# Multi-head attention and an iterative coupled feed-forward block over a batch

A Trainium2 kernel in raw Bass, and a series of changes to it. Each change is traced through the code, then its result is given.

Five engine queues are filled by Python generators and each runs in the order filled; every `wait` names a counter value that an earlier `do` returned. For each batch, `project_qk` normalises tokens and splits Q and K into three bf16 parts, and `lay_rows` spreads these by DMA into `q_rows` and `k_rows`. `maxima` computes row maxima through `q_pad_max` and `max_ps`, and `lay_maxima` appends the negated maxima as extra rows of `q_rows`, so the exponentials in `attention_steps` are shifted by them. Small matmul jobs share PSUM banks through `misc_job` and the marks in `st[bank]`, while output projection and normalisation of neighbouring batches are interleaved with attention, and the three `coupling` cycles of the previous batch follow each batch's attention, interleaved with `maxima`.

## The inputs

The reference program's inputs, by name, type and shape:

~~~text
L0_attn_x: float32 [16, 1024, 256]
L0_attn_Wq: float32 [128, 128]
L0_attn_Wk: float32 [128, 128]
L0_attn_Wv: float32 [128, 128]
L0_attn_Wo: float32 [256, 128]
L0_attn_bo: float32 [256]
L0_ffn_cn_w1: float32 [256, 256]
L0_ffn_cn_b1: float32 [256]
L0_ffn_cn_w2: float32 [256, 128]
L0_ffn_cn_b2: float32 [128]
L0_ffn_cn_w3: float32 [128, 64]
L0_ffn_cn_b3: float32 [64]
L0_ffn_cn_w4: float32 [64, 1]
L0_ffn_cn_b4: float32 [1]
L0_ffn_gc_w1: float32 [256, 128]
L0_ffn_gc_b1: float32 [128]
L0_ffn_gc_w2: float32 [128, 64]
L0_ffn_gc_b2: float32 [64]
L0_ffn_gc_w3: float32 [64, 1]
L0_ffn_gc_b3: float32 [1]
L0_ffn_adaptive_range: float32 [1]
~~~

## The kernel

This version passes the check below.

~~~python
from contextlib import ExitStack
import concourse.bass as bass
from concourse import mybir
F32 = mybir.dt.float32
BF16 = mybir.dt.bfloat16
ACT = mybir.ActivationFunctionType
ALU = mybir.AluOpType
AX = mybir.AxisListType
P = 128
BANK = 512
EPS = 1e-5
TWO_ONES = 1.0 + 16256 * 2.0 ** -23
TERMS = [(0, 0), (0, 1), (0, 2), (1, 0), (1, 1), (2, 0)]
class Queue:
    def __init__(self):
        self.items, self.seen, self.last = [], {}, None
    def wait(self, *marks):
        for mark in marks:
            if mark is None:
                continue
            sem, value = mark
            if self.seen.get(id(sem), 0) < value:
                self.seen[id(sem)] = value
                self.items.append(lambda e, s=sem.sem, v=value: e.wait_ge(s, v))
    def do(self, emit, sem=None, by=1):
        if sem is None:
            self.items.append(emit)
            return None
        sem.value += by
        self.items.append(lambda e: emit(e).then_inc(sem.sem, by))
        self.last = (sem, sem.value)
        return self.last
class Counter:
    def __init__(self, sem):
        self.sem, self.value = sem, 0
def attention_ffn_program(nc, a):
    N, S, E = a["x"].shape
    D = E // 2
    H = 16
    DH = D // H
    HP = H // 2
    NT = S // P
    NH = S // BANK
    TPH = BANK // P
    NG = H // 4
    ROWS = DH * len(TERMS)
    MROWS = 3
    SCALE = 1.0 / float(E // H) ** 0.5
    assert (S, E, DH, NH) == (1024, 256, 8, 2)
    x_dram = a["x"].rearrange("n (p t) e -> n p t e", p=P)
    out_dram = a["out"].rearrange("n (p t) e -> n p t e", p=P)
    with ExitStack() as ctx:
        def sb(name, shape, dt=F32):
            return ctx.enter_context(nc.sbuf_tensor(name, shape, dt))
        def counter(name):
            return Counter(ctx.enter_context(nc.semaphore(name)))
        scoresT_ps = ctx.enter_context(nc.psum_tensor("scoresT_ps", [P, 4 * BANK], F32))
        max_ps = ctx.enter_context(nc.psum_tensor("max_ps", [P, 2 * BANK], F32))
        heads_ps = ctx.enter_context(nc.psum_tensor("heads_ps", [P, BANK], F32))
        misc_ps = ctx.enter_context(nc.psum_tensor("misc_ps", [P, BANK], F32))
        XS = 2
        x_in = sb("x_in", [P, NT, E])
        x_sb = sb("x_sb", [P, XS, NT, E])
        q_rows = sb("q_rows", [P, 2, HP, S], BF16)
        k_rows = sb("k_rows", [P, 2, HP, S], BF16)
        q_pad = sb("q_pad", [P, 2, 2, 2, BANK], BF16)
        q_pad_max = sb("q_pad_max", [P, 2, 2, BANK], BF16)
        v_sb = sb("v_sb", [P, 2, NT, H, DH + 2])
        NP = 2
        p_sb = sb("p_sb", [P, NP, 4, BANK])
        couple = sb("couple", [P, 4, BANK])
        headsT = sb("headsT", [P, NH, NG, BANK])
        parts = sb("parts", [P, 2, 3, S], BF16)
        tok = sb("tok", [P, NT, D])
        feat = sb("feat", [P, S])
        y_sb = sb("y_sb", [P, NT, E])
        y_flat = y_sb[:, :, :].rearrange("p t e -> p (t e)")
        proj_sb = [y_flat[:, 0:BANK], y_flat[:, BANK:2 * BANK]]
        rest_sb = [y_flat[:, 2 * BANK:3 * BANK], y_flat[:, 3 * BANK:4 * BANK]]
        state = sb("state", [P, 2, S])
        wq, wk, wv = sb("wq", [P, D]), sb("wk", [P, D]), sb("wv", [P, D])
        wo = sb("wo", [P, E])
        bo = sb("bo", [P, E])
        w1, w2, w3 = sb("w1", [P, 2, E]), sb("w2", [P, 2, D]), sb("w3", [P, D // 2])
        g1, g2 = sb("g1", [P, 2, D]), sb("g2", [P, D // 2])
        b1, b2, b3 = sb("b1", [P, 2]), sb("b2", [P, 1]), sb("b3", [D // 2, 1])
        gb1, gb2 = sb("gb1", [P, 1]), sb("gb2", [D // 2, 1])
        w4, g3 = sb("w4", [D // 2, 1]), sb("g3", [D // 2, 1])
        w4_all, g3_all = sb("w4_all", [D // 2, P]), sb("g3_all", [D // 2, P])
        b4, gb3, ar = sb("b4", [P, 1]), sb("gb3", [P, 1]), sb("ar", [P, 1])
        b4_half, gb3_half = sb("b4_half", [P, 1]), sb("gb3_half", [P, 1])
        ones = sb("ones", [D // 2, P])
        ident = sb("ident", [P, P])
        sign = sb("sign", [P, 1])
        tenth = sb("tenth", [P, 1])
        ar_token = sb("ar_token", [P, 1])
        ar_global = sb("ar_global", [P, 1])
        shift = sb("shift", [P, 1])
        MU = 2 * 2 * TPH
        max_parts = sb("max_parts", [P, 2, 2, MU])
        max_all = sb("max_all", [P, MU])
        max_rest = sb("max_rest", [P, MU])
        max_split = sb("max_split", [P, 2 * 2, MROWS, TPH], BF16)
        neg_rows = sb("neg_rows", [MROWS * MU, P], BF16)
        ident_bf = sb("ident_bf", [P, P], BF16)
        stats = sb("stats", [P, NT, 6])
        moments = sb("moments", [P, NT, 2])
        rstd = sb("rstd", [P, NT])
        offset = sb("offset", [P, NT])
        minus_half = sb("minus_half", [P, NT])
        recip = sb("recip", [P, H])
        sums = sb("sums", [P, 2, NH])
        mean_g = sb("mean_g", [P, 2])
        hg1, hg2, tg = sb("hg1", [P, 1]), sb("hg2", [D // 2, 1]), sb("tg", [P, 1])
        c_w = counter("weights_loaded")
        c_xin = counter("x_in_loaded")
        c_x = [counter(f"x_loaded{i}") for i in range(XS)]
        c_out = [counter(f"out_stored{i}") for i in range(XS)]
        c_rows = [[counter(f"rows_laid{i}_side{s}") for s in range(2)] for i in range(2)]
        c_mrows = counter("max_rows_laid")
        c_set = counter("constants_set")
        c_set_p = counter("constants_pool")
        c_st = counter("scoresT_done")
        c_pv = counter("pv_done")
        c_mm = counter("max_scores_done")
        c_mi = counter("misc_mm_done")
        c_ff = counter("ffn_mm_done")
        c_exp = counter("exp_done")
        c_act = counter("act_misc_done")
        c_red = counter("max_taken")
        c_dve = counter("dve_misc_done")
        c_pool = counter("pool_done")
        c_pad = counter("q_padded")
        pe, act, dve, pool, sp = Queue(), Queue(), Queue(), Queue(), Queue()
        def load(dst, src):
            return sp.do(lambda e: e.dma_start(dst, src), c_w, 16)
        def load_x_in(b, *free):
            sp.wait(*free)
            loaded_in[b] = sp.do(lambda e: e.dma_start(x_in[:, :, :], x_dram[b]), c_xin, 16)
        def load_x(b):
            slot = b % XS
            if b >= XS:
                sp.wait(stored[b - XS])
            loaded[b] = sp.do(lambda e: e.dma_start(x_sb[:, slot, :, :], x_dram[b]), c_x[slot], 16)
        loaded_in, loaded, stored = {}, {}, {}
        load_x_in(0)
        load(wq[:, :], a["wq_t"])
        load(wk[:, :], a["wk_t"])
        load(wv[:, :], a["wv_t"])
        load(wo[:, :], a["wo_t"])
        load(bo[:, :], a["bo"].partition_broadcast(P))
        load(w1[:, :, :], a["w1"].rearrange("(k p) n -> p k n", p=P))
        load(w2[:, :, :], a["w2"].rearrange("(k p) n -> p k n", p=P))
        load(w3[:, :], a["w3"])
        load(w4[:, :], a["w4"])
        load(g1[:, :, :], a["g1"].rearrange("(k p) n -> p k n", p=P))
        load(g2[:, :], a["g2"])
        load(g3[:, :], a["g3"])
        for k in range(2):
            load(b1[:, k:k + 1], a["b1"][k * P:(k + 1) * P].rearrange("(p k) -> p k", k=1))
        load(b2[:, :], a["b2"].rearrange("(p k) -> p k", k=1))
        load(b3[:, :], a["b3"].rearrange("(p k) -> p k", k=1))
        load(gb1[:, :], a["gb1"].rearrange("(p k) -> p k", k=1))
        load(gb2[:, :], a["gb2"].rearrange("(p k) -> p k", k=1))
        load(b4[:, :], a["b4"].partition_broadcast(P))
        load(gb3[:, :], a["gb3"].partition_broadcast(P))
        weights = load(ar[:, :], a["ar"].partition_broadcast(P))
        m = pool.do(lambda e: e.memset(ident[:, :], 0.0), c_set_p)
        pool.wait(m)
        ident_set = pool.do(lambda e: e.affine_select(
            out=ident[:, :], in_=ident[:, :], compare_op=ALU.not_equal, fill=1.0, base=0,
            pattern=[[-1, P]], channel_multiplier=1), c_set_p)
        pool.wait(ident_set)
        pool.do(lambda e: e.tensor_copy(ident_bf[:, :], ident[:, :]), c_set_p)
        m = pool.do(lambda e: e.memset(minus_half[:, :], -0.5), c_set_p)
        m = pool.do(lambda e: e.memset(v_sb[:, :, :, :, DH:DH + 1], 1.0), c_set_p)
        ones_rows = lambda side: k_rows[64 * side + 32:64 * side + 64, :, :, :].rearrange(
            "p s h n -> p (s h n)").bitcast(F32)
        pool.wait(m)
        rows_set = pool.do(lambda e: e.memset(ones_rows(0), TWO_ONES), c_set_p)
        pool.wait(rows_set)
        sp.wait(rows_set)
        pe.wait(ident_set, weights)
        dve.do(lambda e: e.memset(sign[0:D // 2, :], 1.0))
        dve.do(lambda e: e.memset(sign[D // 2:D, :], -1.0))
        dve.do(lambda e: e.memset(q_pad[:, :, :, :, :], 0.0))
        dve.do(lambda e: e.memset(q_pad_max[:, :, :, :], 0.0))
        dve.do(lambda e: e.memset(heads_ps[:, :], 0.0))
        ones_set = dve.do(lambda e: e.memset(ones[:, :], 1.0), c_set)
        def set_rows():
            sp.wait(dve.do(lambda e: e.memset(ones_rows(1), TWO_ONES), c_set))
        def derive_constants():
            dve.wait(ones_set, weights)
            dve.do(lambda e: e.tensor_scalar(w4_all[:, :], ones[:, :], w4[:, 0:1], None, ALU.mult))
            dve.do(lambda e: e.tensor_scalar(g3_all[:, :], ones[:, :], g3[:, 0:1], None, ALU.mult))
            dve.do(lambda e: e.tensor_scalar(b4_half[:, :], b4[:, :], 0.5, None, ALU.mult))
            dve.do(lambda e: e.tensor_scalar(gb3_half[:, :], gb3[:, :], 0.5, None, ALU.mult))
            dve.do(lambda e: e.tensor_scalar(tenth[:, :], sign[:, :], 0.1, None, ALU.mult))
            dve.do(lambda e: e.tensor_scalar(ar_token[:, :], sign[:, :], ar[:, 0:1], 0.3, ALU.mult, ALU.mult))
            derived = dve.do(lambda e: e.tensor_scalar(ar_global[:, :], sign[:, :], ar[:, 0:1], 0.7,
                                                       ALU.mult, ALU.mult), c_set)
            heads_free[0] = derived
            pe.wait(derived, rows_set)
            act.wait(derived)
            pool.wait(derived)
        st = dict(tok=None, feat=None, y=None, state=None, proj=[None, None], rest=[None, None],
                  mom=[(), ()], recip=None, max_split=None, max_split_read=None, neg_rows_read=None)
        st.update({bank: None for bank in range(4)})
        exp_mark, st_mark, pv_mark, heads_evac = {}, {}, {}, {}
        headsT_read = {}
        rows_laid, mrows_laid = {}, {}
        v_ready, v_read = {}, {}
        main_end = {}
        def pause(n):
            for _ in range(n):
                yield
        banks = [misc_ps[:, :], max_ps[:, 0:BANK], max_ps[:, BANK:2 * BANK], heads_ps[:, :]]
        MISC, MAX, HEADS = 0, (1, 2), 3
        rotation = [MISC, *MAX]
        def misc_job(emits):
            rotation.append(rotation.pop(0))
            bank = rotation[-1]
            pe.wait(st[bank])
            for f in emits[:-1]:
                pe.do(lambda e, f=f: f(e, banks[bank]))
            return bank, pe.do(lambda e: emits[-1](e, banks[bank]), c_mi)
        def row_stats(src, ready, blocks=range(NT)):
            of = slice(blocks[0], blocks[-1] + 1)
            dve.wait(ready)
            for half in {t // TPH for t in blocks}:
                dve.wait(*st["mom"][half])
            for t in blocks:
                m = dve.do(lambda e, t=t: e.bn_stats(stats[:, t, :], src(t)), c_dve)
                yield
            dve.wait(m)
            for t in blocks:
                m = dve.do(lambda e, t=t: e.bn_aggr(moments[:, t, :], stats[:, t, :]), c_dve)
            pool.wait(m)
            m = pool.do(lambda e: e.tensor_scalar(rstd[:, of], moments[:, of, 1], EPS, None, ALU.add), c_pool)
            pool.wait(m)
            m = pool.do(lambda e: e.tensor_tensor(rstd[:, of], rstd[:, of], minus_half[:, of], ALU.pow), c_pool)
            m = pool.do(lambda e: e.tensor_scalar(offset[:, of], moments[:, of, 0], -1.0, None, ALU.mult), c_pool)
            pool.wait(m)
            return pool.do(lambda e: e.tensor_tensor(offset[:, of], offset[:, of], rstd[:, of], ALU.mult), c_pool)
        def normalize(dst, src, ready, *free, blocks=range(NT), late=False):
            helper, c_helper, every = (dve, c_dve, 2) if late else (pool, c_pool, 4)
            helper.wait(ready, *free)
            act.wait(ready, *free)
            for t in blocks:
                if t % every == 0:
                    mp = helper.do(lambda e, t=t: e.tensor_scalar(dst(t), src(t), moments[:, t, 0:1], rstd[:, t:t + 1],
                                                                  ALU.subtract, ALU.mult), c_helper)
                else:
                    ma = act.do(lambda e, t=t: e.activation(dst(t), src(t), ACT.Identity, bias=offset[:, t:t + 1],
                                                            scale=rstd[:, t:t + 1]), c_act)
                    yield
            for half in {t // TPH for t in blocks}:
                st["mom"][half] = [mp, ma]
            return [mp, ma]
        def add_to(xb, y, ready, late):
            adder, c_adder = (dve, c_dve) if late else (pool, c_pool)
            adder.wait(*ready)
            return adder.do(lambda e: e.tensor_tensor(xb, xb, y, ALU.add), c_adder)
        def project_qk(b):
            ready = yield from row_stats(lambda t: x_in[:, t, :], loaded_in[b])
            yield from pause(3)
            ready = yield from normalize(lambda t: tok[:, t, :], lambda t: x_in[:, t, 0:D], ready, st["tok"])
            if b + 1 < N:
                load_x_in(b + 1, *ready)
            for h in range(NH):
                pe.wait(*ready)
                bank, m = misc_job([lambda e, ps, t=t: e.transpose(ps[:, t % TPH * P:(t % TPH + 1) * P], tok[:, t, :],
                                                         ident[:, :]) for t in range(h * TPH, (h + 1) * TPH)])
                st["tok"] = m
                act.wait(m, st["feat"])
                st[bank] = feat_ready = act.do(lambda e, ps=banks[bank], h=h: e.activation(
                    feat[:, h * BANK:(h + 1) * BANK], ps[:, :], ACT.Copy), c_act)
                yield from pause(2)
            for i, w in enumerate((wq, wk)):
                for h in range(NH):
                    cols = slice(h * BANK, (h + 1) * BANK)
                    pe.wait(feat_ready)
                    bank, m = misc_job([lambda e, ps, w=w, c=cols: e.matmul(ps[:, :], w[:, :], feat[:, c],
                                                                  start=True, stop=True)])
                    st["feat"] = m
                    hi, mid, lo = (parts[:, i, j, cols] for j in range(3))
                    proj, rest = proj_sb[h], rest_sb[h]
                    act.wait(m, st["proj"][h], st["y"], *rows_laid.get(b - 1, ()))
                    got = act.do(lambda e, ps=banks[bank], proj=proj: e.activation(proj, ps[:, :], ACT.Copy), c_act)
                    st[bank] = got = act.do(lambda e, ps=banks[bank], hi=hi: e.activation(hi, ps[:, :], ACT.Copy), c_act)
                    pool.wait(got, st["rest"][h])
                    m = pool.do(lambda e, hi=hi, proj=proj, rest=rest: e.tensor_tensor(rest, proj, hi, ALU.subtract),
                                c_pool)
                    st["proj"][h] = m
                    yield from pause(3)
                    dve.wait(m)
                    m = dve.do(lambda e, mid=mid, rest=rest: e.tensor_copy(mid, rest), c_dve)
                    pool.wait(m)
                    st["rest"][h] = parts_ready = pool.do(
                        lambda e, mid=mid, lo=lo, rest=rest: e.tensor_tensor(lo, rest, mid, ALU.subtract), c_pool)
                    yield
            st["y"] = parts_ready
            return feat_ready, parts_ready
        def lay_rows(b, parts_ready, *free):
            slot = b % 2
            sp.wait(parts_ready, *free)
            for last, todo in enumerate((((1, 0), (1, 1), (0, 0)), ((0, 1),))):
                for i, side in todo:
                    rows = (q_rows, k_rows)[i]
                    for n, term in enumerate(TERMS):
                        at = 64 * side + DH * n
                        m = sp.do(lambda e, i=i, s=side, at=at, part=term[i], rows=rows: e.dma_start(
                            rows[at:at + DH, slot, :, :], parts[64 * s:64 * s + 64, i, part, :]), c_rows[slot][last],
                            16)
                rows_laid.setdefault(b, []).append(m)
        def project_v(b, feat_ready, *free):
            for h in range(NH):
                pe.wait(feat_ready)
                bank, m = misc_job([lambda e, ps, t=t: e.matmul(ps[:, t % TPH * P:(t % TPH + 1) * P],
                                                      feat[:, t * P:(t + 1) * P], wv[:, :], start=True, stop=True)
                              for t in range(h * TPH, (h + 1) * TPH)])
                st["feat"] = m
                act.wait(m, *free)
                v_ready[b] = st[bank] = act.do(lambda e, ps=banks[bank], h=h: e.activation(
                    v_sb[:, b % 2, h * TPH:(h + 1) * TPH, :, 0:DH],
                    ps[:, :].rearrange("p (t h d) -> p t h d", t=TPH, h=H), ACT.Copy), c_act)
                yield
        def divide_heads(b, h):
            for t in range(h * TPH, (h + 1) * TPH):
                cols = slice(t % TPH * P, (t % TPH + 1) * P)
                pe.wait(heads_evac[b, h])
                bank, m = misc_job([lambda e, ps, g=g, c=cols: e.transpose(ps[:, g * P:(g + 1) * P], headsT[:, h, g, c],
                                                                 ident[:, :]) for g in range(NG)])
                headsT_read[b, h] = m
                by_head = banks[bank][:, :].rearrange("p (h c) -> p h c", h=H)
                dve.wait(m, st["recip"])
                m = dve.do(lambda e, v=by_head: e.reciprocal(recip[:, :], v[:, :, DH]), c_dve)
                dve.wait(m, st["tok"])
                st[bank] = st["recip"] = done = dve.do(lambda e, t=t, v=by_head: e.tensor_tensor(
                    tok[:, t, :].rearrange("p (h d) -> p h d", h=H), v[:, :, 0:DH],
                    recip[:, :].unsqueeze(2).to_broadcast([P, H, DH]), ALU.mult), c_dve)
                divided[b, h] = done
                yield from pause(2)
        divided = {}
        def project_out(b):
            xb = x_sb[:, b % XS, :, :]
            late = b == N - 1
            for h in range(NH):
                pe.wait(divided[b, h])
                bank, m = misc_job([lambda e, ps, t=t: e.transpose(ps[:, t % TPH * P:(t % TPH + 1) * P], tok[:, t, :],
                                                         ident[:, :]) for t in range(h * TPH, (h + 1) * TPH)])
                st["tok"] = m
                act.wait(m, st["feat"])
                st[bank] = feat_ready = act.do(lambda e, ps=banks[bank], h=h: e.activation(
                    feat[:, h * BANK:(h + 1) * BANK], ps[:, :], ACT.Copy), c_act)
                yield from pause(2)
            for t in range(0, NT, 2):
                pe.wait(feat_ready)
                bank, m = misc_job([lambda e, ps, t=t, u=u: e.matmul(ps[:, u * E:(u + 1) * E],
                                                           feat[:, (t + u) * P:(t + u + 1) * P], wo[:, :],
                                                           start=True, stop=True) for u in range(2)])
                st["feat"] = m
                dve.wait(m, st["y"])
                st[bank] = y_ready = dve.do(lambda e, ps=banks[bank], t=t: e.tensor_tensor(
                    y_sb[:, t:t + 2, :], ps[:, :].rearrange("p (u e) -> p u e", u=2),
                    bo[:, :].unsqueeze(1).to_broadcast([P, 2, E]), ALU.add), c_dve)
                yield from pause(2)
            ready = yield from row_stats(lambda t: y_sb[:, t, :], y_ready)
            yield from pause(3)
            ready = yield from normalize(lambda t: y_sb[:, t, :], lambda t: y_sb[:, t, :], ready,
                                         late=late)
            ready = add_to(xb, y_sb[:, :, :], [*ready, loaded[b]], late)
            yield from pause(8)
            ready = yield from row_stats(lambda t: xb[:, t, :], ready)
            yield from pause(3)
            ready = yield from normalize(lambda t: y_sb[:, t, :], lambda t: xb[:, t, :], ready, late=late)
            normalized[b] = ready
        normalized = {}
        def transpose_state(b):
            ready = normalized[b]
            for half in range(2):
                for h in range(NH):
                    pe.wait(*ready)
                    bank, m = misc_job([lambda e, ps, t=t, f=half: e.transpose(
                        ps[:, t % TPH * P:(t % TPH + 1) * P], y_sb[:, t, f * P:(f + 1) * P], ident[:, :])
                        for t in range(h * TPH, (h + 1) * TPH)])
                    st["y"] = m
                    act.wait(m, st["state"], g_read.get(b - 1))
                    st[bank] = state_ready[b] = act.do(lambda e, ps=banks[bank], f=half, h=h: e.activation(
                        state[:, f, h * BANK:(h + 1) * BANK], ps[:, :], ACT.Copy,
                        accum_out=sums[:, f, h:h + 1]), c_act)
                    yield from pause(2)
        state_ready, g_read, updated = {}, {}, {}
        def finish(b, y_sb, last_use, blocks=range(NT)):
            slot, late = b % XS, b >= N - 2
            of = slice(blocks[0], blocks[-1] + 1)
            for t in blocks[::2]:
                pe.wait(*updated[b, t // TPH])
                bank, m = misc_job([lambda e, ps, t=t, u=u, f=f: e.transpose(
                    ps[:, u * E + f * P:u * E + (f + 1) * P], state[:, f, (t + u) * P:(t + u + 1) * P], ident[:, :])
                    for u in range(2) for f in range(2)])
                st["state"] = m
                act.wait(m, *last_use)
                st[bank] = y_ready = act.do(lambda e, ps=banks[bank], t=t: e.activation(
                    y_sb[:, t:t + 2, :], ps[:, :].rearrange("p (u e) -> p u e", u=2), ACT.Copy), c_act)
                yield from pause(2)
            ready = yield from row_stats(lambda t: y_sb[:, t, :], y_ready, blocks)
            yield from pause(3)
            ready = yield from normalize(lambda t: y_sb[:, t, :], lambda t: y_sb[:, t, :], ready, blocks=blocks,
                                         late=late)
            st["y"] = ready = add_to(x_sb[:, slot, of, :], y_sb[:, of, :], ready, late)
            sp.wait(ready)
            stored[b] = sp.do(lambda e: e.dma_start(out_dram[b][:, of, :], x_sb[:, slot, of, :]), c_out[slot], 16)
            yield
        def maxima(b):
            slot = b % 2
            if b == 0:
                rotation[:] = [MISC]
                reduced.update({n: st[bank] for n, bank in enumerate(MAX)})
            sides = [(h, g, side) for h in range(NH) for g in range(NG) for side in range(2)]
            def pad(h, g, side):
                rows = slice(64 * side, 64 * side + ROWS)
                dve.wait(rows_laid[b][side], pad_read.get(side))
                return dve.do(lambda e: e.tensor_copy(
                    q_pad_max[rows, side, :, :], q_rows[rows, slot, 2 * g:2 * g + 2, h * BANK:(h + 1) * BANK]), c_pad)
            ahead = pad(*sides[0])
            for i, (h, g, side) in enumerate(sides):
                ready, u = ahead, (h * NG + g) % 2
                if i + 1 < len(sides):
                    ahead = pad(*sides[i + 1])
                if side == 0:
                    dve.wait(max_parts_read.get(u))
                n = 0
                for two in range(2):
                    for qb in range(TPH):
                        for kh in range(NH):
                            bank = max_ps[:, n % 2 * BANK:(n % 2 + 1) * BANK]
                            pe.wait(ready, reduced.get(n % 2))
                            pad_read[side] = m = pe.do(lambda e, bank=bank, s=side, t=two, q=qb, k=kh, p=2 * g + two:
                                                       e.matmul(bank, q_pad_max[:, s, t, q * P:(q + 1) * P],
                                                                k_rows[:, slot, p, k * BANK:(k + 1) * BANK],
                                                                start=True, stop=True), c_mm)
                            dve.wait(m)
                            col = (side * 2 + two) * TPH + qb
                            reduced[n % 2] = dve.do(lambda e, bank=bank, k=kh, c=col, u=u: e.tensor_reduce(
                                max_parts[:, u, k, c:c + 1], bank, AX.X, ALU.max), c_red)
                            n += 1
                            if side == 1 and n == 2 * TPH * NH:
                                stream["laying"] = lay_maxima(b, h, g, reduced[(n - 1) % 2])
                                next(stream["laying"])
                            yield
        stream = dict(batch=0, units=None, laying=None, count=0)
        def take_maxima(n):
            for _ in range(n):
                if stream["laying"] is not None and next(stream["laying"], "end") == "end":
                    stream["laying"] = None
                b = stream["batch"]
                if stream["units"] is None and b < N and b in rows_laid:
                    stream["units"] = maxima(b)
                if stream["units"] is not None:
                    next(stream["units"])
                    stream["count"] += 1
                    if stream["count"] == (b + 1) * PER_BATCH:
                        stream["units"] = None
                        stream["batch"] += 1
        PER_GROUP = 2 * 2 * TPH * NH
        PER_BATCH = PER_GROUP * NH * NG
        SPLIT_TIME = 4
        reduced, pad_read, max_parts_read = {}, {}, {}
        def lay_maxima(b, h, g, ready):
            u = (h * NG + g) % 2
            dve.wait(ready, st["max_split"])
            max_parts_read[u] = m = dve.do(lambda e: e.tensor_tensor(
                max_all[:, :], max_parts[:, u, 0, :], max_parts[:, u, 1, :], ALU.max), c_dve)
            by_head = lambda tile: tile[:, :].rearrange("p (s q) -> p s q", q=TPH)
            hi, mid, lo = (max_split[:, :, j, :] for j in range(MROWS))
            pool.wait(m, st["max_split_read"])
            m = pool.do(lambda e: e.tensor_copy(hi, by_head(max_all)), c_pool)
            pool.wait(m)
            m = pool.do(lambda e: e.tensor_tensor(by_head(max_rest), by_head(max_all), hi, ALU.subtract), c_pool)
            pool.wait(m)
            m = pool.do(lambda e: e.tensor_copy(mid, by_head(max_rest)), c_pool)
            pool.wait(m)
            st["max_split"] = m = pool.do(lambda e: e.tensor_tensor(lo, by_head(max_rest), mid, ALU.subtract), c_pool)
            for _ in range(SPLIT_TIME):
                yield
            pe.wait(m)
            bank, m = misc_job([lambda e, ps: e.matmul(
                ps[0:MU * MROWS, 0:P], max_split[:, :, :, :].rearrange("p s j q -> p (s j q)"), ident_bf[:, :],
                start=True, stop=True)])
            st["max_split_read"] = m
            act.wait(m, st["neg_rows_read"])
            st[bank] = m = act.do(lambda e, ps=banks[bank]: e.activation(neg_rows[:, :], ps[0:MU * MROWS, 0:P], ACT.Copy,
                                                           scale=-1.0), c_act)
            sp.wait(m, main_end.get(b - 2))
            for side in range(2):
                for two in range(2):
                    at, n = 64 * side + ROWS, MROWS * TPH * (2 * side + two)
                    m = sp.do(lambda e, at=at, n=n, p=2 * g + two: e.dma_start(
                        q_rows[at:at + MROWS, b % 2, p, h * BANK:(h + 1) * BANK],
                        neg_rows[n:n + MROWS * TPH, :]), c_mrows, 16)
            st["neg_rows_read"] = mrows_laid[b, h, g] = m
        step_no = [0]
        LAY_TIME = 16
        PAD_AT = 4
        def needed(b, group):
            return min(b * PER_BATCH + (group + 1) * PER_GROUP + LAY_TIME, N * PER_BATCH)
        def pace(b, pieces):
            group, piece = divmod(pieces - 1 + 3 * (NT - PAD_AT), 3 * NT)
            return max(1, -(-(needed(b, group + 1) - stream["count"]) // (3 * NT - piece)))
        def pad_unit(b, h, g):
            u = (h * NG + g) % 2
            while stream["count"] < needed(b, h * NG + g) and stream["batch"] in rows_laid:
                take_maxima(1)
            while (b, h, g) not in mrows_laid:
                take_maxima(1)
            dve.wait(*rows_laid[b], mrows_laid[b, h, g], unit_read.get((0, u)))
            for side in range(2):
                rows = slice(64 * side, 64 * side + ROWS + MROWS)
                padded[b, h, g] = dve.do(lambda e, r=rows, s=side: e.tensor_copy(
                    q_pad[r, u, s, :, :], q_rows[r, b % 2, 2 * g:2 * g + 2, h * BANK:(h + 1) * BANK]), c_pad)
        padded = {}
        def attention_steps(b):
            slot = b % 2
            todo = [(h, g, kb) for h in range(NH) for g in range(NG) for kb in range(NT)]
            last = None
            def scores(n, h, g, kb, two):
                pair = 2 * g + two
                pe.wait(padded[b, h, g], exp_mark.get((n - 1, two)), ffn_banks[0])
                for side in range(2):
                    bank = scoresT_ps[:, (2 * two + side) * BANK:(2 * two + side + 1) * BANK]
                    f = lambda e, s=side, bank=bank: e.matmul(
                        bank, k_rows[:, slot, pair, kb * P:(kb + 1) * P], q_pad[:, (h * NG + g) % 2, s, two, :],
                        start=True, stop=True)
                    m = pe.do(f, c_st if side else None)
                unit_read[0, (h * NG + g) % 2] = m
                act.wait(m, pv_mark.get(n - NP), ffn_temps[0])
                exp_mark[n, two] = act.do(lambda e: e.activation(
                    p_sb[:, n % NP, 2 * two:2 * two + 2, :].rearrange("p h n -> p (h n)"),
                    scoresT_ps[:, 2 * two * BANK:(2 * two + 2) * BANK], ACT.Exp, scale=SCALE), c_exp)
            def weigh(n, h, g, kb):
                pe.wait(exp_mark[n, 0], exp_mark[n, 1], v_ready[b])
                if kb == 0:
                    pe.wait(heads_free[0])
                for j in range(4):
                    f = lambda e, j=j: e.matmul(
                        heads_ps[32 * j:32 * j + DH + 1, :], v_sb[:, slot, kb, 4 * g + j, 0:DH + 1],
                        p_sb[:, n % NP, j, :], start=(kb == 0), stop=(kb == NT - 1))
                    m = pe.do(f, c_pv if j == 3 else None)
                pv_mark[n] = m
                if kb == NT - 1:
                    act.wait(m, headsT_read.get((b - 1, h)))
                    heads_free[0] = heads_evac[b, h] = act.do(lambda e: e.activation(
                        headsT[:, h, g, :], heads_ps[:, :], ACT.Copy), c_act)
            units = [(b, h, g) for h in range(NH) for g in range(NG)] + [(b + 1, 0, 0)]
            if (b, 0, 0) not in padded:
                pad_unit(b, 0, 0)
            for h, g, kb in todo:
                if kb == PAD_AT:
                    nxt = units[h * NG + g + 1]
                    if nxt[0] in rows_laid:
                        pad_unit(*nxt)
                n = step_no[0]
                step_no[0] += 1
                scores(n, h, g, kb, 0)
                yield "piece"
                scores(n, h, g, kb, 1)
                yield "piece"
                if last:
                    weigh(*last)
                last = (n, h, g, kb)
                yield "step"
            weigh(*last)
            main_end[b] = pv_mark[last[0]]
        unit_read = {}
        heads_free, ffn_banks, ffn_temps = [None], [None], [None]
        def coupling(b):
            h1 = lambda c, m: p_sb[:, 0, 2 * c + m, :]
            h2 = lambda c: p_sb[:, 1, c, :]
            h3 = lambda c: p_sb[0:D // 2, 1, 2 + c, :]
            tf = lambda c: couple[:, c, :]
            twist_a, twist_b = couple[:, 2, :], couple[:, 3, :]
            bank = lambda c, i: scoresT_ps[:, (2 * c + i) * BANK:(2 * c + i + 1) * BANK]
            n = step_no[0] - 1
            before = [main_end.get(b + 1), exp_mark.get((n, 0)), exp_mark.get((n, 1))]
            pe.wait(*before)
            act.wait(*before)
            pool.wait(*before)
            dve.wait(*before)
            cols = [slice(c * BANK, (c + 1) * BANK) for c in range(NH)]
            ready = {c: [state_ready[b]] for c in range(NH)}
            tw = [None, None]
            gl = global_net(b)
            next(gl)
            hidden, scaled = {}, {}
            def first(c, m):
                pe.wait(*ready[c])
                for k in range(2):
                    mk = matmul(bank(c, m), w1[:, k, m * P:(m + 1) * P], state[:, k, cols[c]], k, 2)
                    if k == 0:
                        yield
                hidden[c] = gelu(h1(c, m), bank(c, m), b1[:, m:m + 1], mk)
            def second(c):
                pe.wait(hidden[c])
                for k in range(2):
                    mk = matmul(bank(c, 0), w2[:, k, :], h1(c, k), k, 2)
                    if k == 0:
                        yield
                hidden[c] = gelu(h2(c), bank(c, 0), b2[:, 0:1], mk)
            def third(c):
                pe.wait(hidden[c])
                mk = matmul(bank(c, 1)[0:D // 2, :], w3[:, :], h2(c), 0, 1)
                hidden[c] = gelu(h3(c), bank(c, 1)[0:D // 2, :], b3[:, 0:1], mk)
                return
                yield
            def fourth(c):
                pe.wait(hidden[c])
                mk = matmul(bank(c, 0), w4_all[:, :], h3(c), 0, 1)
                act.wait(mk, *(last_tf.get(c) or ()))
                wrote = act.do(lambda e: e.activation(tf(c), bank(c, 0), ACT.Tanh, bias=b4_half[:, 0:1],
                                                      scale=0.5), c_act)
                ffn_banks[0] = wrote
                ffn_temps[0] = mk
                act.wait(wrote, shift_ready[b])
                cs = act.do(lambda e: e.activation(tf(c), tf(c), ACT.Identity, bias=shift[:, 0:1],
                                                   scale=ar_token[:, 0:1]), c_act)
                scaled[c] = cs
                return
                yield
            def twist(c):
                pool.wait(scaled[c], tw[0])
                t1 = pool.do(lambda e: e.tensor_tensor(twist_a, tf(c), state[:, 1, cols[c]], ALU.mult), c_pool)
                dve.wait(scaled[c], tw[1])
                t2 = dve.do(lambda e: e.tensor_tensor(twist_b, tf(c), state[:, 0, cols[c]], ALU.mult), c_dve)
                last_tf[c] = [t1, t2]
            def update(c):
                A, B = state[:, 0, cols[c]], state[:, 1, cols[c]]
                pool.wait(*last_tf[c])
                u1 = pool.do(lambda e: e.tensor_tensor(A, A, twist_a, ALU.add), c_pool)
                dve.wait(*last_tf[c])
                u2 = dve.do(lambda e: e.tensor_tensor(B, B, twist_b, ALU.subtract), c_dve)
                tw[:] = [u1, u2]
                ready[c] = [u1, u2]
            def matmul(out, lhs, rhs, k, of):
                return pe.do(lambda e: e.matmul(out, lhs, rhs, start=(k == 0), stop=(k == of - 1)),
                             c_ff if k == of - 1 else None)
            def gelu(dst, src, bias, mk):
                act.wait(mk)
                return act.do(lambda e: e.activation(dst, src, ACT.Gelu, bias=bias), c_act)
            for cycle in range(3):
                for layer, room, half, step in (
                        (first(0, 0), 1, 1, update), (first(0, 1), 1, 0, None), (first(1, 0), 1, 0, None),
                        (second(0), 1, 0, None), (first(1, 1), 2, 0, None), (third(0), 1, 0, None),
                        (second(1), 1, 0, None), (fourth(0), 2, 0, None), (third(1), 2, 0, twist),
                        (fourth(1), 2, 0, update), (nothing(), 2, 1, twist)):
                    for _ in layer:
                        yield 1
                    yield room
                    if step and half in scaled:
                        step(half)
                    next(gl, None)
            update(1)
            for c in range(NH):
                updated[b, c] = ready[c]
        last_tf, shift_ready = {}, {}
        def global_net(b):
            dve.wait(state_ready[b])
            m = dve.do(lambda e: e.tensor_tensor(mean_g[:, :], sums[:, :, 0], sums[:, :, 1], ALU.add), c_dve)
            dve.wait(m)
            g_read[b] = m
            m = dve.do(lambda e: e.tensor_scalar(mean_g[:, :], mean_g[:, :], 1.0 / S, None, ALU.mult), c_dve)
            yield
            pe.wait(m)
            bank, m = misc_job([lambda e, ps, k=k: e.matmul(ps[:, 0:1], g1[:, k, :], mean_g[:, k:k + 1], start=(k == 0),
                                                  stop=(k == 1)) for k in range(2)])
            act.wait(m)
            st[bank] = m = act.do(lambda e, ps=banks[bank]: e.activation(hg1[:, :], ps[:, 0:1], ACT.Gelu, bias=gb1[:, 0:1]), c_act)
            yield
            pe.wait(m)
            bank, m = misc_job([lambda e, ps: e.matmul(ps[0:D // 2, 0:1], g2[:, :], hg1[:, :], start=True, stop=True)])
            act.wait(m)
            st[bank] = m = act.do(lambda e, ps=banks[bank]: e.activation(hg2[:, :], ps[0:D // 2, 0:1], ACT.Gelu,
                                                           bias=gb2[:, 0:1]), c_act)
            yield
            pe.wait(m)
            bank, m = misc_job([lambda e, ps: e.matmul(ps[:, 0:1], g3_all[:, :], hg2[:, :], start=True, stop=True)])
            act.wait(m)
            st[bank] = m = act.do(lambda e, ps=banks[bank]: e.activation(tg[:, :], ps[:, 0:1], ACT.Tanh, bias=gb3_half[:, 0:1],
                                                           scale=0.5), c_act)
            pool.wait(m)
            shift_ready[b] = pool.do(lambda e: e.tensor_scalar(shift[:, :], tg[:, :], ar_global[:, 0:1], tenth[:, 0:1],
                                                               ALU.mult, ALU.add), c_pool)
            yield
        def valid(b):
            return 0 <= b < N
        def take(gen, n):
            for _ in range(n):
                if next(gen, "end") == "end":
                    return False
            return True
        def nothing():
            return
            yield
        for b in range(-2, N + 2):
            kept = {}
            if valid(b - 1) and (b - 1) not in loaded:
                load_x(b - 1)
            def background(b=b, kept=kept):
                if valid(b - 2) and b < N:
                    yield from pause(3)
                    yield from finish(b - 2, y_sb, [st["y"]])
                if valid(b - 1) and b < N:
                    yield from divide_heads(b - 1, 1)
                    yield from project_out(b - 1)
                    yield from pause(3)
                    yield from transpose_state(b - 1)
                if valid(b + 2):
                    kept["qk"] = yield from project_qk(b + 2)
            back = background()
            if valid(b):
                pieces, first_half = 0, 3 * (NG * NT + 2)
                for _ in attention_steps(b):
                    pieces += 1
                    take_maxima(pace(b, pieces))
                    if not take(back, 1) and pieces > first_half and (b, 0) not in divided:
                        back = divide_heads(b, 0)
                        take(back, 1)
                take(back, 1000)
                if (b, 0) not in divided:
                    take(divide_heads(b, 0), 1000)
            elif b < 0:
                for n in range(1000):
                    if not take(back, 1):
                        break
                    take_maxima(1)
                    if b == -2 and n == NT:
                        set_rows()
                if b == -2:
                    derive_constants()
            values = nothing()
            if valid(b + 2):
                lay_rows(b + 2, kept["qk"][1], main_end.get(b))
                values = project_v(b + 2, kept["qk"][0], main_end.get(b))
            late = nothing()
            if b == N - 1:
                load_x(N - 1)
                st.update({MAX[0]: reduced[0], MAX[1]: reduced[1], HEADS: heads_free[0]})
                rotation[:] = [MISC, *MAX, HEADS]
                def late_out():
                    yield from divide_heads(N - 1, 1)
                    yield from project_out(N - 1)
                late = late_out()
            elif b == N:
                for last in range(max(0, N - 2), N - 1):
                    late = finish(last, x_in, [*st["mom"][0], *st["mom"][1]])
                    take(late, 2 * NT // 2)
                take(transpose_state(N - 1), 1000)
            elif b == N + 1:
                first, second = (finish(N - 1, x_in, [st["y"]], range(h * TPH, (h + 1) * TPH)) for h in range(NH))
                take(first, TPH)
                while take(second, 1) | take(first, 1):
                    pass
            if valid(b - 1):
                for n, room in enumerate(coupling(b - 1)):
                    take_maxima(room)
                    take(late, 2)
                    if n % 4 == 3:
                        take(values, 1)
            take(values, 1000)
            take(late, 1000)
        for b in range(max(0, N - XS), N):
            sp.wait(stored[b])
        block = ctx.enter_context(nc.Block())
        for register, queue in ((block.sync, sp), (block.tensor, pe), (block.scalar, act), (block.vector, dve),
                                (block.gpsimd, pool)):
            @register
            def _(e, queue=queue):
                for f in queue.items:
                    f(e)
def kernel(**inputs):
    import numpy as np
    import concourse.bacc as bacc
    from concourse.bass_utils import run_bass_kernel_spmd
    arr = {k: np.asarray(v) for k, v in inputs.items()}
    by_side = lambda w: np.ascontiguousarray(w.reshape(8, 2, 8, 128).transpose(3, 1, 2, 0).reshape(128, 128))
    given = {
        "x": arr["L0_attn_x"],
        "wq_t": by_side(arr["L0_attn_Wq"]), "wk_t": by_side(arr["L0_attn_Wk"]),
        "wv_t": np.ascontiguousarray(arr["L0_attn_Wv"].T), "wo_t": np.ascontiguousarray(arr["L0_attn_Wo"].T),
        "bo": arr["L0_attn_bo"],
        "w1": arr["L0_ffn_cn_w1"], "b1": arr["L0_ffn_cn_b1"], "w2": arr["L0_ffn_cn_w2"], "b2": arr["L0_ffn_cn_b2"],
        "w3": arr["L0_ffn_cn_w3"], "b3": arr["L0_ffn_cn_b3"], "w4": arr["L0_ffn_cn_w4"], "b4": arr["L0_ffn_cn_b4"],
        "g1": arr["L0_ffn_gc_w1"], "gb1": arr["L0_ffn_gc_b1"], "g2": arr["L0_ffn_gc_w2"], "gb2": arr["L0_ffn_gc_b2"],
        "g3": arr["L0_ffn_gc_w3"], "gb3": arr["L0_ffn_gc_b3"], "ar": arr["L0_ffn_adaptive_range"],
    }
    nc = bacc.Bacc("TRN2", target_bir_lowering=False, num_devices=1)
    arrays, aps = {}, {}
    for name, v in given.items():
        v = np.ascontiguousarray(v)
        arrays[f"in_{name}"] = v
        aps[name] = nc.dram_tensor(f"in_{name}", v.shape, mybir.dt.from_np(v.dtype), kind="ExternalInput").ap()
    aps["out"] = nc.dram_tensor("out", given["x"].shape, F32, kind="ExternalOutput").ap()
    attention_ffn_program(nc, aps)
    r = run_bass_kernel_spmd(nc, [arrays], core_ids=[0])
    return r.results[0]["out"]
~~~

## The check

Each version is built for the chip and then run in the instruction-level simulator with its race detector on. The run must end, and the outputs must be finite and agree with the reference within bounds. A version can fail by a data race (a PSUM bank conflict among them), a semaphore race, a deadlock, NaN or inf, wrong values, a read of memory that it has not written, or a refusal by the build. The simulator fills memory that was never written with NaN and refuses most reads of bytes that still belong to an earlier tile.

## Change 1, to the kernel above

~~~diff
--- before.py
+++ after.py
@@ -310,8 +310,7 @@
                     for n, term in enumerate(TERMS):
                         at = 64 * side + DH * n
                         m = sp.do(lambda e, i=i, s=side, at=at, part=term[i], rows=rows: e.dma_start(
-                            rows[at:at + DH, slot, :, :], parts[64 * s:64 * s + 64, i, part, :]), c_rows[slot][last],
-                            16)
+                            rows[at:at + DH, slot, :, :], parts[64 * s:64 * s + 64, i, part, :]), c_rows[slot][side], 16)
                 rows_laid.setdefault(b, []).append(m)
         def project_v(b, feat_ready, *free):
             for h in range(NH):
~~~

The row-laying DMAs in `lay_rows` now increment `c_rows[slot][side]`, chosen by the side they write, instead of `c_rows[slot][last]`, chosen by issue group. Two things are to be checked: whether the two marks in `rows_laid[b]` together still cover all 24 DMAs for `pad_unit` and `project_qk`, and whether side 1 of `k_rows` has landed before the first `maxima` matmul reads all its partitions.

Per slot, `lay_rows` issues six `k_rows` DMAs for side 0, six for side 1, six `q_rows` DMAs for side 0, then six for side 1. Each adds 16 to its side's semaphore, so in batch 0 `c_rows[0][0]` reaches 192 with the third group and `c_rows[0][1]` reaches 192 with the fourth. Those are the two appended marks. They need all 12 + 12 DMAs, and `pad_unit` and `project_qk` wait for both.

The first `maxima` matmul waits for `ready`, the side 0 copy, which waited only for `c_rows[0][0]` at 192. The side 1 `k_rows` DMAs stand ahead of the side 0 `q_rows` DMAs on `sp`. All have slowest dimensions 8 and 64, so each runs on the same lowest-numbered eight DMA engines. The Trainium skill's page "DMA: Bandwidth & Descriptors" states that a semaphore increment lands only after every earlier write from that engine. The total of 192 needs the last DMA's increments from all eight, so side 1 of `k_rows` has landed.

Verdict: it passes the check.

Result: the version passed the check.

## Change 2, to the kernel above

~~~diff
--- before.py
+++ after.py
@@ -224,14 +224,14 @@
             for f in emits[:-1]:
                 pe.do(lambda e, f=f: f(e, banks[bank]))
             return bank, pe.do(lambda e: emits[-1](e, banks[bank]), c_mi)
-        def row_stats(src, ready, blocks=range(NT)):
+        def row_stats(src, ready, blocks=range(NT), every=2):
             of = slice(blocks[0], blocks[-1] + 1)
             dve.wait(ready)
             for half in {t // TPH for t in blocks}:
                 dve.wait(*st["mom"][half])
             for t in blocks:
                 m = dve.do(lambda e, t=t: e.bn_stats(stats[:, t, :], src(t)), c_dve)
-                yield
+                yield from pause(every)
             dve.wait(m)
             for t in blocks:
                 m = dve.do(lambda e, t=t: e.bn_aggr(moments[:, t, :], stats[:, t, :]), c_dve)
@@ -262,7 +262,7 @@
             adder.wait(*ready)
             return adder.do(lambda e: e.tensor_tensor(xb, xb, y, ALU.add), c_adder)
         def project_qk(b):
-            ready = yield from row_stats(lambda t: x_in[:, t, :], loaded_in[b])
+            ready = yield from row_stats(lambda t: x_in[:, t, :], loaded_in[b], every=2 if b > 1 else 1)
             yield from pause(3)
             ready = yield from normalize(lambda t: tok[:, t, :], lambda t: x_in[:, t, 0:D], ready, st["tok"])
             if b + 1 < N:
@@ -276,6 +276,7 @@
                 st[bank] = feat_ready = act.do(lambda e, ps=banks[bank], h=h: e.activation(
                     feat[:, h * BANK:(h + 1) * BANK], ps[:, :], ACT.Copy), c_act)
                 yield from pause(2)
+            splitter, c_split = (dve, c_dve) if b == 0 else (pool, c_pool)
             for i, w in enumerate((wq, wk)):
                 for h in range(NH):
                     cols = slice(h * BANK, (h + 1) * BANK)
@@ -288,16 +289,16 @@
                     act.wait(m, st["proj"][h], st["y"], *rows_laid.get(b - 1, ()))
                     got = act.do(lambda e, ps=banks[bank], proj=proj: e.activation(proj, ps[:, :], ACT.Copy), c_act)
                     st[bank] = got = act.do(lambda e, ps=banks[bank], hi=hi: e.activation(hi, ps[:, :], ACT.Copy), c_act)
-                    pool.wait(got, st["rest"][h])
-                    m = pool.do(lambda e, hi=hi, proj=proj, rest=rest: e.tensor_tensor(rest, proj, hi, ALU.subtract),
-                                c_pool)
+                    splitter.wait(got, st["rest"][h])
+                    m = splitter.do(lambda e, hi=hi, proj=proj, rest=rest: e.tensor_tensor(rest, proj, hi,
+                                                                                           ALU.subtract), c_split)
                     st["proj"][h] = m
                     yield from pause(3)
                     dve.wait(m)
                     m = dve.do(lambda e, mid=mid, rest=rest: e.tensor_copy(mid, rest), c_dve)
-                    pool.wait(m)
-                    st["rest"][h] = parts_ready = pool.do(
-                        lambda e, mid=mid, lo=lo, rest=rest: e.tensor_tensor(lo, rest, mid, ALU.subtract), c_pool)
+                    splitter.wait(m)
+                    st["rest"][h] = parts_ready = splitter.do(
+                        lambda e, mid=mid, lo=lo, rest=rest: e.tensor_tensor(lo, rest, mid, ALU.subtract), c_split)
                     yield
             st["y"] = parts_ready
             return feat_ready, parts_ready
@@ -420,8 +421,8 @@
             sides = [(h, g, side) for h in range(NH) for g in range(NG) for side in range(2)]
             def pad(h, g, side):
                 rows = slice(64 * side, 64 * side + ROWS)
-                dve.wait(rows_laid[b][side], pad_read.get(side))
-                return dve.do(lambda e: e.tensor_copy(
+                pool.wait(rows_laid[b][side], pad_read.get(side))
+                return pool.do(lambda e: e.tensor_copy(
                     q_pad_max[rows, side, :, :], q_rows[rows, slot, 2 * g:2 * g + 2, h * BANK:(h + 1) * BANK]), c_pad)
             ahead = pad(*sides[0])
             for i, (h, g, side) in enumerate(sides):
@@ -502,7 +503,7 @@
             st["neg_rows_read"] = mrows_laid[b, h, g] = m
         step_no = [0]
         LAY_TIME = 16
-        PAD_AT = 4
+        PAD_AT = 5
         def needed(b, group):
             return min(b * PER_BATCH + (group + 1) * PER_GROUP + LAY_TIME, N * PER_BATCH)
         def pace(b, pieces):
@@ -764,7 +765,7 @@
                 for n, room in enumerate(coupling(b - 1)):
                     take_maxima(room)
                     take(late, 2)
-                    if n % 4 == 3:
+                    if n % 8 == 7:
                         take(values, 1)
             take(values, 1000)
             take(late, 1000)
~~~

The change moves the `q_pad_max` copies to `pool` and batch 0's split subtractions to `dve`, and alters the spacing of `row_stats`, `PAD_AT` and `project_v`. Two things are to be checked: whether every `c_pad` value awaited proves its own copy finished when `pad` and `pad_unit` increment it from different engines, and whether the `st["rest"]` and `st["proj"]` marks order `rest_sb` and `proj_sb` reuse across batches.

`pad` now adds to `c_pad` from `pool` and `pad_unit` adds from `dve`, and no wait keeps the two engines' copies in emission order. A value given to a `pool` copy can be reached through later `dve` copies, which is a fault, but `pad_unit` is first emitted in `attention_steps(0)`. Batch 0 leaves `c_dve` marks in `st["rest"][h]` and `st["proj"][h]`; in batch 1 `splitter.wait(got, st["rest"][h])` and the `act.wait` honour them, so that reuse is ordered.

An earlier clash lies in pass b = -1. The first `take_maxima` puts both sides' copies on `pool`; side 1 covers partitions 64–111. After eight units `row_stats` puts the 128-partition `rstd` operation directly behind, waiting only for `bn_aggr`. Only side 0 matmuls are emitted by then, so no mark leads back to the side 1 copy.

The Trainium skill's page "GPSIMD Engine Reference" states that a Q7 core starts the next Pool instruction once its own share is done. Shares go by position: core 0 reads partitions 64–79 in the copy, core 4 in `rstd`. Both can read them at once, and two cores reading the same sixteen partitions together can corrupt data.

Verdict: it fails with a data race.

Result: the version failed with a data race.

~~~text
RaceCondition: Serialization hazard (Pool instruction with Q7 core 0 reading SBUF partitions 64-79 then Pool instruction with Q7 core 4 reading SBUF partitions 64-79): the earlier instruction is Pool instruction #19 and engine Pool is only synchronized with Pool instructions through #18 when the current instruction issues; two Q7 cores both reading, or both writing, the same 16 SBUF partitions at the same time can corrupt data and hang the Pool engine (seen on trn2 hardware). Make the Pool engine wait for the earlier instruction's completion before it issues the current one.
Earlier instruction:
I-43995 :  PL TensorCopy wait:S[rows_laid0_side1]>=96 out=[dt.bfloat16@q_pad_max_set+132096:[[2048, 48], [1, 1024]]] in=[dt.bfloat16@q_rows_set+1048576:[[16384, 48], [1024, 2], [1, 512]]]  update:S[q_padded]++1
Current instruction:
[cut]
~~~

## Change 3, to the kernel above

~~~diff
--- before.py
+++ after.py
@@ -650,9 +650,9 @@
             for cycle in range(3):
                 for layer, room, half, step in (
                         (first(0, 0), 1, 1, update), (first(0, 1), 1, 0, None), (first(1, 0), 1, 0, None),
-                        (second(0), 1, 0, None), (first(1, 1), 2, 0, None), (third(0), 1, 0, None),
+                        (second(0), 2, 0, None), (first(1, 1), 2, 0, None), (third(0), 1, 0, None),
                         (second(1), 1, 0, None), (fourth(0), 2, 0, None), (third(1), 2, 0, twist),
-                        (fourth(1), 2, 0, update), (nothing(), 2, 1, twist)):
+                        (fourth(1), 1, 0, update), (nothing(), 2, 1, twist)):
                     for _ in layer:
                         yield 1
                     yield room
~~~

The change gives `second(0)` one more unit of `take_maxima` room in `coupling` and `fourth(1)` one fewer, keeping each cycle's total. Two things are to be checked: whether the moved `lay_maxima` jobs keep `misc_ps` reuse ordered through `st[bank]` among `global_net` and `project_v`, and whether the in-order engine queues still contain no circular wait through `max_parts_read`, `reduced` and `pad_read`.

After `rotation[:] = [MISC]`, the jobs of `lay_maxima`, `global_net` and `project_v` take bank 0 while maxima are still being produced. `misc_job` puts `pe.wait(st[bank])` before the first matmul, and each of the three emits its ACT evacuation and stores that mark in `st[bank]` before its next `yield`. `take_maxima(room)` runs only while the other generators stand at a `yield`, so no job can come between another job and its mark. The room moves 1 to 2 and 2 to 1, leaving 22 units per cycle.

Each matmul waits for `ready` and `reduced.get(n % 2)`, each reduction for its matmul, each `pad` for `pad_read.get(side)`. At a group's 32nd unit `lay_maxima` at once emits the combine that reads `max_parts[:, u, ...]` and sets `max_parts_read[u]`, whatever the room. Every awaited mark was returned by a `do` emitted earlier, and each queue keeps emission order. The earliest unfinished item therefore always has its waits met, and no circle can form.

Verdict: it passes the check.

Result: the version passed the check.

## Change 4, to the kernel above

~~~diff
--- before.py
+++ after.py
@@ -224,14 +224,14 @@
             for f in emits[:-1]:
                 pe.do(lambda e, f=f: f(e, banks[bank]))
             return bank, pe.do(lambda e: emits[-1](e, banks[bank]), c_mi)
-        def row_stats(src, ready, blocks=range(NT)):
+        def row_stats(src, ready, blocks=range(NT), every=2):
             of = slice(blocks[0], blocks[-1] + 1)
             dve.wait(ready)
             for half in {t // TPH for t in blocks}:
                 dve.wait(*st["mom"][half])
             for t in blocks:
                 m = dve.do(lambda e, t=t: e.bn_stats(stats[:, t, :], src(t)), c_dve)
-                yield
+                yield from pause(every)
             dve.wait(m)
             for t in blocks:
                 m = dve.do(lambda e, t=t: e.bn_aggr(moments[:, t, :], stats[:, t, :]), c_dve)
@@ -262,7 +262,7 @@
             adder.wait(*ready)
             return adder.do(lambda e: e.tensor_tensor(xb, xb, y, ALU.add), c_adder)
         def project_qk(b):
-            ready = yield from row_stats(lambda t: x_in[:, t, :], loaded_in[b])
+            ready = yield from row_stats(lambda t: x_in[:, t, :], loaded_in[b], every=2 if b > 1 else 1)
             yield from pause(3)
             ready = yield from normalize(lambda t: tok[:, t, :], lambda t: x_in[:, t, 0:D], ready, st["tok"])
             if b + 1 < N:
@@ -276,6 +276,7 @@
                 st[bank] = feat_ready = act.do(lambda e, ps=banks[bank], h=h: e.activation(
                     feat[:, h * BANK:(h + 1) * BANK], ps[:, :], ACT.Copy), c_act)
                 yield from pause(2)
+            splitter, c_split = (dve, c_dve) if b == 0 else (pool, c_pool)
             for i, w in enumerate((wq, wk)):
                 for h in range(NH):
                     cols = slice(h * BANK, (h + 1) * BANK)
@@ -295,9 +296,9 @@
                     yield from pause(3)
                     dve.wait(m)
                     m = dve.do(lambda e, mid=mid, rest=rest: e.tensor_copy(mid, rest), c_dve)
-                    pool.wait(m)
-                    st["rest"][h] = parts_ready = pool.do(
-                        lambda e, mid=mid, lo=lo, rest=rest: e.tensor_tensor(lo, rest, mid, ALU.subtract), c_pool)
+                    splitter.wait(m)
+                    st["rest"][h] = parts_ready = splitter.do(
+                        lambda e, mid=mid, lo=lo, rest=rest: e.tensor_tensor(lo, rest, mid, ALU.subtract), c_split)
                     yield
             st["y"] = parts_ready
             return feat_ready, parts_ready
@@ -420,8 +421,8 @@
             sides = [(h, g, side) for h in range(NH) for g in range(NG) for side in range(2)]
             def pad(h, g, side):
                 rows = slice(64 * side, 64 * side + ROWS)
-                dve.wait(rows_laid[b][side], pad_read.get(side))
-                return dve.do(lambda e: e.tensor_copy(
+                pool.wait(rows_laid[b][side], pad_read.get(side))
+                return pool.do(lambda e: e.tensor_copy(
                     q_pad_max[rows, side, :, :], q_rows[rows, slot, 2 * g:2 * g + 2, h * BANK:(h + 1) * BANK]), c_pad)
             ahead = pad(*sides[0])
             for i, (h, g, side) in enumerate(sides):
~~~

The change moves the `q_pad_max` copies to `pool` and batch 0's second split subtraction to `dve`, and spaces out the `row_stats` steps. Two things are to be checked: whether the `lo` subtraction's `c_split` mark orders `rest_sb` against the next `pool` write of it, and whether each `c_pad` value identifies a finished copy when `pad` runs on `pool` and `pad_unit` on `dve`.

In batch 0 `pool` writes `rest` and `dve` reads it twice, for the copy into `mid` and for the `lo` subtraction. `splitter.wait(m)` places `lo` after `mid`, and its `c_dve` value goes into `st["rest"][h]`. The next writer runs `pool.wait(got, st["rest"][h])`, so `rest_sb` is ordered.

`c_pad` receives increments from `pool` in `pad` and from `dve` in `pad_unit`, and no wait keeps the two engines' copies in emission order, so a value no longer identifies one finished copy. That fault first matters once `attention_steps(0)` emits a `pad_unit`.

Pass b = -1 comes before. There `pool` receives the side 0 copy, the side 1 copy on partitions 64–111, and then, from `project_qk(1)`, the `rstd` operation on 128 partitions. The last waits only for `bn_aggr` on `dve`, which has followed eight side 0 matmuls and none of side 1. Pool work is dealt to Q7 cores in sixteens by position in the instruction, and a finished core goes on alone. Core 4 can thus read partitions 64–79 for `rstd` while core 0 still reads them for the copy, and two cores reading the same sixteen partitions together can corrupt data.

Verdict: it fails with a data race.

Result: the version failed with a data race.

~~~text
RaceCondition: Serialization hazard (Pool instruction with Q7 core 0 reading SBUF partitions 64-79 then Pool instruction with Q7 core 4 reading SBUF partitions 64-79): the earlier instruction is Pool instruction #23 and engine Pool is only synchronized with Pool instructions through #22 when the current instruction issues; two Q7 cores both reading, or both writing, the same 16 SBUF partitions at the same time can corrupt data and hang the Pool engine (seen on trn2 hardware). Make the Pool engine wait for the earlier instruction's completion before it issues the current one.
Earlier instruction:
I-43998 :  PL TensorCopy wait:S[rows_laid0_side1]>=96 out=[dt.bfloat16@q_pad_max_set+132096:[[2048, 48], [1, 1024]]] in=[dt.bfloat16@q_rows_set+1048576:[[16384, 48], [1024, 2], [1, 512]]]  update:S[q_padded]++1
Current instruction:
[cut]
~~~

## Change 5, to the kernel above

~~~diff
--- before.py
+++ after.py
@@ -224,14 +224,14 @@
             for f in emits[:-1]:
                 pe.do(lambda e, f=f: f(e, banks[bank]))
             return bank, pe.do(lambda e: emits[-1](e, banks[bank]), c_mi)
-        def row_stats(src, ready, blocks=range(NT)):
+        def row_stats(src, ready, blocks=range(NT), every=2):
             of = slice(blocks[0], blocks[-1] + 1)
             dve.wait(ready)
             for half in {t // TPH for t in blocks}:
                 dve.wait(*st["mom"][half])
             for t in blocks:
                 m = dve.do(lambda e, t=t: e.bn_stats(stats[:, t, :], src(t)), c_dve)
-                yield
+                yield from pause(every)
             dve.wait(m)
             for t in blocks:
                 m = dve.do(lambda e, t=t: e.bn_aggr(moments[:, t, :], stats[:, t, :]), c_dve)
@@ -262,7 +262,7 @@
             adder.wait(*ready)
             return adder.do(lambda e: e.tensor_tensor(xb, xb, y, ALU.add), c_adder)
         def project_qk(b):
-            ready = yield from row_stats(lambda t: x_in[:, t, :], loaded_in[b])
+            ready = yield from row_stats(lambda t: x_in[:, t, :], loaded_in[b], every=2 if b > 1 else 1)
             yield from pause(3)
             ready = yield from normalize(lambda t: tok[:, t, :], lambda t: x_in[:, t, 0:D], ready, st["tok"])
             if b + 1 < N:
@@ -276,6 +276,7 @@
                 st[bank] = feat_ready = act.do(lambda e, ps=banks[bank], h=h: e.activation(
                     feat[:, h * BANK:(h + 1) * BANK], ps[:, :], ACT.Copy), c_act)
                 yield from pause(2)
+            splitter, c_split = (dve, c_dve) if b == 0 else (pool, c_pool)
             for i, w in enumerate((wq, wk)):
                 for h in range(NH):
                     cols = slice(h * BANK, (h + 1) * BANK)
@@ -288,16 +289,16 @@
                     act.wait(m, st["proj"][h], st["y"], *rows_laid.get(b - 1, ()))
                     got = act.do(lambda e, ps=banks[bank], proj=proj: e.activation(proj, ps[:, :], ACT.Copy), c_act)
                     st[bank] = got = act.do(lambda e, ps=banks[bank], hi=hi: e.activation(hi, ps[:, :], ACT.Copy), c_act)
-                    pool.wait(got, st["rest"][h])
-                    m = pool.do(lambda e, hi=hi, proj=proj, rest=rest: e.tensor_tensor(rest, proj, hi, ALU.subtract),
-                                c_pool)
+                    splitter.wait(got, st["rest"][h])
+                    m = splitter.do(lambda e, hi=hi, proj=proj, rest=rest: e.tensor_tensor(rest, proj, hi,
+                                                                                           ALU.subtract), c_split)
                     st["proj"][h] = m
                     yield from pause(3)
                     dve.wait(m)
                     m = dve.do(lambda e, mid=mid, rest=rest: e.tensor_copy(mid, rest), c_dve)
-                    pool.wait(m)
-                    st["rest"][h] = parts_ready = pool.do(
-                        lambda e, mid=mid, lo=lo, rest=rest: e.tensor_tensor(lo, rest, mid, ALU.subtract), c_pool)
+                    splitter.wait(m)
+                    st["rest"][h] = parts_ready = splitter.do(
+                        lambda e, mid=mid, lo=lo, rest=rest: e.tensor_tensor(lo, rest, mid, ALU.subtract), c_split)
                     yield
             st["y"] = parts_ready
             return feat_ready, parts_ready
@@ -502,7 +503,7 @@
             st["neg_rows_read"] = mrows_laid[b, h, g] = m
         step_no = [0]
         LAY_TIME = 16
-        PAD_AT = 4
+        PAD_AT = 5
         def needed(b, group):
             return min(b * PER_BATCH + (group + 1) * PER_GROUP + LAY_TIME, N * PER_BATCH)
         def pace(b, pieces):
@@ -764,7 +765,7 @@
                 for n, room in enumerate(coupling(b - 1)):
                     take_maxima(room)
                     take(late, 2)
-                    if n % 4 == 3:
+                    if n % 8 == 7:
                         take(values, 1)
             take(values, 1000)
             take(late, 1000)
~~~

The change runs batch 0's split subtractions on `dve`, spaces out `row_stats`, raises `PAD_AT` to 5 and issues `project_v` steps less often during `coupling`. Two things are to be checked: whether `st["proj"]`, `st["rest"]` and `st["y"]` order `y_sb` aliases when the splitter returns to `pool`, and whether the later `pad_unit` call and its `pace` still leave the queues free of a circular wait.

`proj_sb` and `rest_sb` cut the 2048 columns of `y_sb` into four runs of 512. In batch 0 all three split steps run on `dve` with a wait between each. `st["proj"][h]` is the count of the subtraction that reads `proj`, `st["rest"][h]` that of the `lo` subtraction. In batch 1's `wq` jobs `act` waits for `st["proj"][h]` and `st["y"]`, and `pool` for `st["rest"][h]`, all on `c_dve`, which only `dve` increments. From then on the split's own marks are `c_pool` values; the last one needs every earlier one, so `st["y"]` frees both halves for `project_out`.

At `kb == PAD_AT` the next unit goes into the `q_pad` half last used one group back, and `unit_read.get((0, u))` is that group's final score matmul, already emitted. `needed` is unchanged, and `pace` adds an offset of 3 × 3 pieces instead of 3 × 4. The two `project_v` steps move to n = 7 and 15, and `row_stats` only gains yields. Every awaited mark was returned by an earlier `do`, and queues keep emission order, so the earliest unfinished item can always proceed.

Verdict: it passes the check.

Result: the version passed the check.

## Change 6, on top of change 5

~~~diff
--- before.py
+++ after.py
@@ -503,7 +503,7 @@
             st["neg_rows_read"] = mrows_laid[b, h, g] = m
         step_no = [0]
         LAY_TIME = 16
-        PAD_AT = 5
+        PAD_AT = 4
         def needed(b, group):
             return min(b * PER_BATCH + (group + 1) * PER_GROUP + LAY_TIME, N * PER_BATCH)
         def pace(b, pieces):
@@ -515,10 +515,10 @@
                 take_maxima(1)
             while (b, h, g) not in mrows_laid:
                 take_maxima(1)
-            dve.wait(*rows_laid[b], mrows_laid[b, h, g], unit_read.get((0, u)))
+            pool.wait(*rows_laid[b], mrows_laid[b, h, g], unit_read.get((0, u)))
             for side in range(2):
                 rows = slice(64 * side, 64 * side + ROWS + MROWS)
-                padded[b, h, g] = dve.do(lambda e, r=rows, s=side: e.tensor_copy(
+                padded[b, h, g] = pool.do(lambda e, r=rows, s=side: e.tensor_copy(
                     q_pad[r, u, s, :, :], q_rows[r, b % 2, 2 * g:2 * g + 2, h * BANK:(h + 1) * BANK]), c_pad)
         padded = {}
         def attention_steps(b):
@@ -765,7 +765,7 @@
                 for n, room in enumerate(coupling(b - 1)):
                     take_maxima(room)
                     take(late, 2)
-                    if n % 8 == 7:
+                    if n % 4 == 3:
                         take(values, 1)
             take(values, 1000)
             take(late, 1000)
~~~

The change moves the `q_pad` copies of `pad_unit` from `dve` to `pool`, and restores `PAD_AT` to 4 and the `project_v` spacing to every fourth step. Two things are to be checked: whether a `c_pad` value awaited by `pe` proves its own copy finished while `pad` still increments it from `dve`, and whether `pool`, waiting on `mrows_laid` and `unit_read`, cannot block work those marks need.

`padded[b, h, g]` is the `c_pad` value of the second `pool` copy, while `pad` adds from `dve`. At the first unit 48 maxima units are out, with four `dve` copies, so the `pool` copies are values 5 and 6. The fifth `dve` copy, at unit 49, does not wait for `pool`, so 6 can be reached with the side 1 copy unfinished. That is a fault, but the clash below arises as that copy issues, before its count can be misread. `mrows_laid` and `unit_read` marks come from work emitted earlier, so `pool` blocks none of it.

The last `pool` work of `project_qk(1)` is the 128-partition `lo` subtraction for i = 1, h = 1. Next come the copies of `pad_unit(0, 0, 0)`. They wait for `rows_laid[0]` and `mrows_laid[0, 0, 0]`, and neither depends on batch 1's `lo`.

The side 1 copy covers partitions 64–114. By the Trainium skill's page "GPSIMD Engine Reference", a Q7 core goes on once its share is done. Shares go by position in the instruction, so core 0 can read partitions 64–79 for the copy while core 4 still reads them for `lo`, and two cores reading the same sixteen partitions together can corrupt data.

Verdict: it fails with a data race.

Result: the version failed with a data race.

~~~text
RaceCondition: Serialization hazard (Pool instruction with Q7 core 4 reading SBUF partitions 64-79 then Pool instruction with Q7 core 0 reading SBUF partitions 64-79): the earlier instruction is Pool instruction #35 and engine Pool is only synchronized with Pool instructions through #34 when the current instruction issues; two Q7 cores both reading, or both writing, the same 16 SBUF partitions at the same time can corrupt data and hang the Pool engine (seen on trn2 hardware). Make the Pool engine wait for the earlier instruction's completion before it issues the current one.
Earlier instruction:
[cut]
~~~

## Change 7, on top of change 1

~~~diff
--- before.py
+++ after.py
@@ -304,9 +304,8 @@
         def lay_rows(b, parts_ready, *free):
             slot = b % 2
             sp.wait(parts_ready, *free)
-            for last, todo in enumerate((((1, 0), (1, 1), (0, 0)), ((0, 1),))):
-                for i, side in todo:
-                    rows = (q_rows, k_rows)[i]
+            for side in range(2):
+                for i, rows in enumerate((q_rows, k_rows)):
                     for n, term in enumerate(TERMS):
                         at = 64 * side + DH * n
                         m = sp.do(lambda e, i=i, s=side, at=at, part=term[i], rows=rows: e.dma_start(
~~~

The change reorders `lay_rows` to issue all `q_rows` and `k_rows` DMAs of side 0 before those of side 1, appending one mark per side. Two things are to be checked: whether `k_rows` partitions of side 1 are written before the side 0 `maxima` matmuls, which read all partitions, and whether the two `c_rows[slot][side]` marks in `rows_laid[b]` cover every DMA that reads `parts`.

`pad(*sides[0])` waits for `rows_laid[b][0]`, which in batch 0 is `c_rows[0][0]` at 192: six `q_rows` and six `k_rows` DMAs of side 0. All twelve side 1 DMAs are issued behind these and count on `c_rows[0][1]`. The first `maxima` matmul waits for `ready`, the count of the side 0 copy, and for `reduced.get(n % 2)`, an ACT evacuation. The side 1 copy, which waits for `rows_laid[b][1]`, has a `c_pad` value one higher and is not awaited.

That matmul reads `k_rows[:, slot, p, k * BANK:(k + 1) * BANK]`, all 128 partitions. `ones_rows` fills 32–63 and 96–127, side 0 fills 0–47, and only the side 1 `k_rows` DMAs, the last six of this `lay_rows` call, write 64–95. No wait puts them before the matmul, and the zero rows of `q_pad_max` do not cancel a NaN.

The two marks do cover 12 + 12 DMAs, so `parts` is safe for `project_qk`. The first matmul can still read up to 32 partitions of `k_rows` that nothing has written.

Verdict: it reads memory that it has not written, or goes out of bounds.

Result: the version read memory that it had not written, or went out of bounds.

~~~text
RuntimeError: Attempt to read data for sbuf tensor k_rows (id: 9) accessed memory that's partially uninitialized
~~~
